# A change to a kernel

A Trainium2 kernel in raw Bass. Each change is traced through the code before it is run; then its result is given, and at the end why.

## The inputs

The reference program's inputs, by name, type and shape:

~~~text
x: float32 [64, 128, 256]
adj: int32 [64, 128, 128]
L0_gnn_ln1_g: float32 [256]
L0_gnn_ln1_b: float32 [256]
L0_gnn_ln2_g: float32 [256]
L0_gnn_ln2_b: float32 [256]
L0_gnn_wq: float32 [256, 256]
L0_gnn_bq: float32 [256]
L0_gnn_wk: float32 [256, 256]
L0_gnn_bk: float32 [256]
L0_gnn_wv: float32 [256, 256]
L0_gnn_bv: float32 [256]
L0_gnn_wo: float32 [256, 256]
L0_gnn_bo: float32 [256]
L0_gnn_w1: float32 [256, 1024]
L0_gnn_b1: float32 [1024]
L0_gnn_w2: float32 [1024, 256]
L0_gnn_b2: float32 [256]
L1_gnn_Wq: float32 [256, 256]
L1_gnn_Wk: float32 [256, 256]
L1_gnn_Wv: float32 [256, 256]
L1_gnn_Wo: float32 [256, 256]
L1_gnn_bo: float32 [256]
L1_gnn_gamma: float32 [256]
L1_gnn_beta: float32 [256]
~~~

## The kernel

This version passes the check below. Parts that the changes do not touch are left out, as marked.

~~~python
import concourse.bass as bass
from concourse import mybir
from contextlib import ExitStack
GRAPHS, NODES, D = 64, 128, 256
HEADS = 8
HD = D // HEADS
HIDDEN = 4 * D
PER = 4
GROUPS = GRAPHS // PER + 1
TOK = PER * NODES
KT = D // 128
HT = HIDDEN // 128
HPT = 128 // HD
WARM = 10
EPS = 1e-5
SCALE0 = 1.0 / float(HD) ** 0.5
SCALE1 = 1.0 / float(D) ** 0.5
MASKED = -1.0e30
SPLIT = {n: i + 1 for i, n in enumerate(("wk", "wq", "wv", "w1", "w2", "qk1", "vo1"))}
ALL = slice(None)
def size(g):
    return 2 if isinstance(g, int) and g in (0, GROUPS - 1) else PER
def pairs(g):
    return range(size(g) // 2)
def graph0(g):
    return 0 if isinstance(g, int) and g == 0 else PER * g - 2
def pair0(g):
    return 0 if isinstance(g, int) and g == 0 else 2 * g - 1
def ln0(g):
    return 0 if isinstance(g, int) and g == 0 else 13 * g - 6
def ln_end(g):
    return ln0(g) + 3 * size(g) + 1
def is_last(g):
    return isinstance(g, int) and g == GROUPS - 1
def toks(g):
    return slice(0, NODES * size(g))
def of_pair(q):
    return slice(2 * q, 2 * q + 2)
def build(nc, x, adj, ln1_g, ln1_b, ln2_g, ln2_b, wq, bq, wk, bk, wv, bv, wo, bo, w1, b1, w2, b2,
          wq1, wk1, wv1, wo1, bo1, gamma, beta, out):
    f32, f32r, i32 = mybir.dt.float32, mybir.dt.float32r, mybir.dt.int32
    ALU, ACT = mybir.AluOpType, mybir.ActivationFunctionType
    def group_of(t, inner, g):
        if isinstance(g, int) and g == 0:
            return t[0:2].rearrange(f"b {inner} -> n b {inner[-1]}")
        if isinstance(g, int) and g == GROUPS - 1:
            return t[GRAPHS - 2:GRAPHS].rearrange(f"b {inner} -> n b {inner[-1]}")
        return t[2:GRAPHS - 2].rearrange(f"(g b) {inner} -> g n b {inner[-1]}", b=PER)[g - 1]
    with ExitStack() as ctx:
        def sb(name, shape, dt=f32):
            return ctx.enter_context(nc.sbuf_tensor(name, shape, dt))
        def sem(name):
            return ctx.enter_context(nc.semaphore(name))
        def parts(name, shape):
            return sb(name + "_hi", shape, f32r), sb(name + "_lo", shape, f32r)
        wq_p, wk_p, wv_p = (parts(n, [128, KT, D]) for n in ("wq", "wk", "wv"))
        wo_p = parts("wo", [128, KT, D])
# ... lines 58 to 63 left out
        COLS = sum(k for _, _, k in vectors)
# ... lines 65 to 85 left out
        kT = sb("kT", [128, KT, TOK])
        v = sb("v", [128, PER, HEADS, HD])
        p_s = sb("p_s", [128, HPT, 4, NODES])
        neg_max = sb("neg_max", [128, HPT, 4])
        psum = sb("psum", [128, HPT, 4])
        rsum = sb("rsum", [128, HPT, 4])
        pT = sb("pT", [128, HPT, 4, NODES])
        avT = parts("avT", [128, 4, NODES])
        x1 = sb("x1", [128, PER, D])
        x1_b2 = sb("x1_b2", [128, PER, D])
        n2T = parts("n2T", [128, KT, TOK])
        hT = parts("hT", [128, HT, TOK])
        x2 = sb("x2", [128, PER, D])
        x2T_f = sb("x2T_f", [128, KT, TOK])
        x2T = parts("x2T", [128, KT, TOK])
        tT = sb("tT", [128, KT, TOK])
        vo = sb("vo", [128, PER, D])
        p1 = sb("p1", [128, PER, NODES])
        p1T = sb("p1T", [128, PER, NODES])
        neg_max1 = sb("neg_max1", [128, PER])
        sum1 = sb("sum1", [128, PER])
        rsum1 = sb("rsum1", [128, PER])
        y = sb("y", [128, PER, D])
        own = {"x2": xs[:, 0:2, :], "y": xs[:, 2:4, :], "x2T_f": qT, "x2T": nxT, "tT": kT, "vo": x_bo,
               "p1": adj_s, "p1T": bias0}
        usual = {"x2": x2, "y": y, "x2T_f": x2T_f, "x2T": x2T, "tT": tT, "vo": vo, "p1": p1, "p1T": p1T}
        def home(n, g):
            return (own if is_last(g) else usual)[n]
        def flat(t):
            return t.rearrange("p t n -> p (t n)")
        def square(t):
            return flat(t).rearrange("p (t n) -> p t n", t=KT)
        raw = {"wk": x1[:, 0:KT, :], "wq": x1[:, KT:2 * KT, :], "wv": square(pen1[:, :, :]),
               "wq1": x2[:, 0:KT, :], "wk1": x2[:, KT:2 * KT, :],
               "wv1": square(p1[:, :, :]), "wo1": square(p1T[:, :, :])}
        raw["wo"] = kT[:, :, 2 * NODES:]
        w1_raw = (flat(x2T_f[:, :, :]), flat(tT[:, :, :]))
        w2_raw = (y[:, :, :], vo[:, :, :])
        l1_T = {"wq1": x1_b2[:, 0:KT, :], "wk1": x1_b2[:, KT:2 * KT, :], "wv1": x2[:, 0:KT, :]}
        bv_cols = x1[:, KT, :].rearrange("p (t n) -> p t n", t=KT)
        lns = {n: dict(stats=sb(f"stats{n}", [128, PER, 6]), mv=sb(f"mv{n}", [128, PER, 2]),
                       ve=sb(f"ve{n}", [128, PER]), rstd=sb(f"rstd{n}", [128, PER])) for n in (1, 2, 3, 4)}
        def ln_of(n, g):
            return lns[4 if n == 3 and is_last(g) else n]
        bank = [ctx.enter_context(nc.psum_tensor(f"bank{i}", [128, 512], f32)) for i in range(8)]
        av_bank, wo_bank = 0, 1
        up_bank = (4, 5, 6, 7)
        down_bank = (4, 5)
        nx_bank, k_bank, q_bank, v_bank = (6, 7), (5, 6), (5, 4), (6, 5)
        x2_bank, t_bank, s1_bank, vo_bank = (7, 4), (7, 4), 5, (6, 7)
        p1_bank, av1_bank, n2_bank = 4, (6, 7), (6, 7)
        usual_banks = dict(up=up_bank, down=down_bank, n2=n2_bank, x2=x2_bank, t=t_bank, s1=s1_bank, vo=vo_bank,
                           p1=p1_bank, av1=av1_bank)
        own_banks = dict(up=(0, 1, 2, 3), down=(0,), n2=(2, 3), x2=(2, 3), t=(2, 3), s1=1, vo=(0,), p1=3, av1=(2,))
        l1_bank, l1_mm_bank = (5, 4, 5), (7, 5)
        def at(n, g):
            if n == "n2" and isinstance(g, int) and g == 0:
                return own_banks["n2"]
            return (own_banks if is_last(g) else usual_banks)[n]
        w_load = {n: sem(f"{n}_load") for n in ("wk", "wq", "wv", "wo", "w1", "w2", "l1")}
        vec_load, row_load, bo_load = sem("vec_load"), sem("row_load"), sem("bo_load")
# ... lines 147 to 157 left out
        pe_k, pe_q, pe_v = sem("pe_k"), sem("pe_q"), sem("pe_v")
        pe_s, pe_pT, pe_av, pe_wo = sem("pe_s"), sem("pe_pT"), sem("pe_av"), sem("pe_wo")
        pe_n2T = sem("pe_n2T")
        pe_up, pe_down = sem("pe_up"), sem("pe_down")
# ... lines 162 to 165 left out
        act_k, act_q, act_v = sem("act_k"), sem("act_q"), sem("act_v")
        act_p, act_pT = sem("act_p"), sem("act_pT")
        act_attn, act_wo, dve_wo = sem("act_attn"), sem("act_wo"), sem("dve_wo")
        act_n2T = sem("act_n2T")
# ... lines 170 to 176 left out
        dve_pT, dve_attn, dve_x1 = sem("dve_pT"), sem("dve_attn"), sem("dve_x1")
# ... lines 178 to 197 left out
            def load_x(g):
                if not (isinstance(g, int) and g <= 1):
                    sp.wait_ge(ln_dve[1], ln0(g))
                    sp.wait_ge(pool_xbo, g)
                sp.dma_start(xs[:, 0:size(g), :], group_of(x, "n d", g)).then_inc(x_load, 16)
            def load_adj(g):
                sp.wait_ge(pool_bias, g)
                sp.dma_start(adj_i[:, 0:size(g), :], group_of(adj, "n k", g)).then_inc(adj_load, 16)
            def load_weight(n, dst, src):
                sp.dma_start(dst, src.rearrange("(t p) n -> p t n", p=128)).then_inc(w_load[n], 16)
            def store(g):
                sp.wait_ge(pool_out, 2 * g + 2)
                sp.dma_start(group_of(out, "n d", g), y[:, 0:size(g), :]).then_inc(out_store, 16)
            def load_row(dst, src, signal):
                sp.dma_start(dst[:, :], src.rearrange("(a d) -> a d", a=1).to_broadcast([128, D])).then_inc(signal, 16)
# ... lines 213 to 250 left out
        def _(pe):
            mm, tr = nc.tensor.matmul, nc.tensor.transpose
            def mm3(out, a, b, first=True, last=True):
                (a_hi, a_lo), (b_hi, b_lo) = a, b
                mm(out, a_hi, b_hi, start=first, stop=False)
                mm(out, a_hi, b_lo, start=False, stop=False)
                return mm(out, a_lo, b_hi, start=False, stop=last)
            def both(p, *index):
                return [part[index] for part in p]
            def nodes(b):
                return slice(128 * b, 128 * b + 128)
            def row(b):
                return slice(D * (b % 2), D * (b % 2) + D)
            def vector_columns():
                pe.wait_ge(vec_load, VECS_ALL)
                pe.wait_ge(pool_ident, 2)
                tr(bank[4][:, 0:COLS], vec_rows[:, :], ident[0:COLS, 0:COLS]).then_inc(pe_cols, 1)
            def shift_columns(dst, w, b, cols_out):
                for m in range(cols_out):
                    for t in range(KT):
                        last = mm(dst[:, m:m + 1], w(t, m), b[:, t:t + 1], start=(t == 0), stop=(t == KT - 1))
                return last
            def shifts_kq():
                pe.wait_ge(dve_cols, 1)
                for i, n in enumerate(("wk", "wq")):
                    pe.wait_ge(w_load[n], 16)
                    last = shift_columns(bank[2][:, KT * i:KT * i + KT], lambda t, m: raw[n][:, t, nodes(m)],
                                         cols["ln1_b"], KT)
                last.then_inc(pe_shift, 1)
            def shift_v():
                pe.wait_ge(w_load["wv"], 16)
                shift_columns(bank[5][:, 0:KT], lambda t, m: raw["wv"][:, t, nodes(m)],
                              cols["ln1_b"], KT).then_inc(pe_shift, 1)
            def shift_bo():
                pe.wait_ge(dve_shift, 6)
                pe.wait_ge(w_load["wo"], 16)
                for t in range(KT):
                    last = mm(bank[4][:, 0:D], bv_cols[:, t, :], raw["wo"][:, t, :], start=(t == 0), stop=(t == KT - 1))
                last.then_inc(pe_shift, 1)
            def shifts_up():
                pe.wait_ge(w_load["w1"], 32)
                shift_columns(bank[7], lambda t, m: w1_raw[t][:, nodes(m)], cols["ln2_b"], HT).then_inc(pe_shift, 1)
            def warm(k):
                for _ in range(k):
                    mm(bank[0][:, 0:128], ident[:, :], ident[:, :], start=True, stop=True)
# ... lines 296 to 316 left out
            def norm_transpose(g):
# ... lines 318 to 321 left out
                for t in range(KT):
                    for b in range(size(g)):
                        last = tr(bank[nx_bank[t]][:, nodes(b)], nx[:, b, 128 * t:128 * t + 128], ident[:, :])
                    last.then_inc(pe_nxT, 1)
            def project_k(g, m):
                if isinstance(g, int) and g <= 2:
                    if g == 1:
                        pe.wait_ge(dve_nxT, 4)
                        pe.wait_ge(act_l1, 2)
                    elif g == 2:
                        pe.wait_ge(dve_lo, SPLIT["vo1"])
                if m == 1 and not (isinstance(g, int) and g <= 1):
                    pe.wait_ge(act_v, pair0(g) + 1)
                for t in range(KT):
                    last = mm3(bank[k_bank[m]][:, toks(g)], both(wk_p, ALL, t, nodes(m)), both(nxT, ALL, t, toks(g)),
                               t == 0, t == KT - 1)
                last.then_inc(pe_k, 1)
            def project_q(g, m, B=False):
# ... lines 340 to 343 left out
                for t in range(KT):
                    last = mm3(bank[q_bank[m]][:, toks(g)], both(wq_p, ALL, t, nodes(m)), both(nxT, ALL, t, toks(g)),
                               t == 0, t == KT - 1)
                last.then_inc(pe_q, 1)
            def project_v(g, q):
                if q == 0:
                    pe.wait_ge(dve_nxT, 2 * g + 2)
                for b in (2 * q, 2 * q + 1):
                    for t in range(KT):
                        last = mm3(bank[v_bank[q]][:, row(b)], both(nxT, ALL, t, nodes(b)), both(wv_p, ALL, t),
                                   t == 0, t == KT - 1)
                last.then_inc(pe_v, 1)
            def scores(g, q):
                if q == 0:
                    pe.wait_ge(act_k, 2 * g + 2)
                    pe.wait_ge(act_q, 2 * g + 2)
                pe.wait_ge(dve_x1, pair0(g) + q)
                if isinstance(g, int) and g == 1:
                    pe.wait_ge(dve_n2T, 2)
                for place in range(4):
                    b, t = 2 * q + place // 2, place % 2
                    for r in range(HPT):
                        part = slice(HD * r, HD * r + HD)
                        last = mm(bank[r][:, nodes(place)], qT[part, t, nodes(b)], kT[part, t, nodes(b)],
                                  start=True, stop=True, tile_position=(HD * r, 0))
                last.then_inc(pe_s, 1)
            def p_transpose(g, q):
                for r in range(HPT):
                    pe.wait_ge(dve_p, 4 * (pair0(g) + q) + r + 1)
                    for place in range(4):
                        last = tr(bank[r][:, nodes(place)], p_s[:, r, place, :], ident[:, :])
                    last.then_inc(pe_pT, 1)
            def attend(g, q):
                pe.wait_ge(act_pT, 2 * (pair0(g) + q) + 2)
                pe.wait_ge(dve_pT, 2 * (pair0(g) + q) + 2)
                pe.wait_ge(act_v, pair0(g) + q + 1)
                for place in range(4):
                    b, t = 2 * q + place // 2, place % 2
                    for r in range(HPT):
                        last = mm(bank[av_bank][HD * r:HD * r + HD, nodes(place)], v[:, b, HPT * t + r, :],
                                  pT[:, r, place, :], start=True, stop=True, tile_position=(0, HD * r))
                last.then_inc(pe_av, 1)
            def out_project(g, q):
                if isinstance(g, int) and g == 0:
                    pe.wait_ge(dve_wo, 1)
                pe.wait_ge(dve_attn, pair0(g) + q + 1)
                for b in range(2):
                    for t in range(KT):
                        last = mm3(bank[wo_bank][:, row(b)], both(avT, ALL, 2 * b + t), both(wo_p, ALL, t),
                                   t == 0, t == KT - 1)
                last.then_inc(pe_wo, 1)
            def n2_transpose(g, P, B):
                if P:
                    pe.wait_ge(act_k, 2 * g + 4)
                if B:
                    pe.wait_ge(act_t, g)
                pe.wait_ge(ln_dve[2], ln_end(g))
                for t in range(KT):
                    for b in range(size(g)):
                        last = tr(bank[at("n2", g)[t]][:, nodes(b)], nx[:, b, 128 * t:128 * t + 128], ident[:, :])
                    last.then_inc(pe_n2T, 1)
            def mlp_up(g, j, A):
                if j == 0:
                    pe.wait_ge(dve_n2T, 2 * g + 2)
                if is_last(g):
                    if j >= 4:
                        pe.wait_ge(dve_h, HT * g + j - 3)
                elif j == 0:
                    pe.wait_ge(act_p1T, g)
                elif j == 1 and A:
                    pe.wait_ge(act_v, pair0(g + 1) + size(g + 1) // 2)
                elif j == 2:
                    pe.wait_ge(dve_y, graph0(g) - 2 if not isinstance(g, int) or g > 1 else graph0(g))
                elif j == 3:
                    pe.wait_ge(dve_y, graph0(g))
                elif j >= 4:
                    pe.wait_ge(dve_h, HT * g + j - 3)
                for t in range(KT):
                    last = mm3(bank[at("up", g)[j % 4]][:, toks(g)], both(w1_p, ALL, t, nodes(j)), both(n2T, ALL, t, toks(g)),
                               t == 0, t == KT - 1)
                last.then_inc(pe_up, 1)
            def mlp_down(g, q):
                if q == 0:
                    pe.wait_ge(dve_h, HT * g + 5)
                for b in (2 * q, 2 * q + 1):
                    for j in range(HT):
                        if b == 0:
                            pe.wait_ge(dve_h, HT * g + j + 1)
                        last = mm3(bank[at("down", g)[q]][:, row(b)], both(hT, ALL, j, nodes(b)), both(w2_p, ALL, j),
                                   j == 0, j == HT - 1)
                last.then_inc(pe_down, 1)
            def x2_transpose(g):
                pe.wait_ge(dve_x2, pair0(g) + size(g) // 2)
                for t in range(KT):
                    for b in range(size(g)):
                        last = tr(bank[at("x2", g)[t]][:, nodes(b)], home("x2", g)[:, b, 128 * t:128 * t + 128], ident[:, :])
                    last.then_inc(pe_x2T, 1)
# ... lines 441 to 458 left out
            def vo_project(g, q, A):
# ... lines 460 to 463 left out
                for b in (2 * q, 2 * q + 1):
                    for t in range(KT):
                        last = mm3(bank[at("vo", g)[q]][:, row(b)], both(home("x2T", g), ALL, t, nodes(b)), both(vo1_p, ALL, t),
                                   t == 0, t == KT - 1)
                last.then_inc(pe_vo, 1)
            def p1_transpose(g):
                pe.wait_ge(act_p1, graph0(g) + size(g))
                for b in range(size(g)):
                    last = tr(bank[at("p1", g)][:, nodes(b)], home("p1", g)[:, b, :], ident[:, :])
                last.then_inc(pe_p1T, 1)
            def attend1(g):
# ... lines 475 to 478 left out
                for q in pairs(g):
                    for b in (2 * q, 2 * q + 1):
                        last = mm(bank[at("av1", g)[q]][:, row(b)], home("p1T", g)[:, b, :], home("vo", g)[:, b, :], start=True, stop=True)
                    last.then_inc(pe_av1, 1)
            def turn(gp, ga, gb):
                P, A, B = gp is not None, ga is not None, gb is not None
                A2 = A and size(ga) > 2
                first = isinstance(gb, int) and gb == 0
                if first:
                    pe.wait_ge(dve_lo, SPLIT["w1"])
                for j in range(4):
                    if first and j == 3:
                        pe.wait_ge(dve_lo, SPLIT["qk1"])
                    mlp_up(gb, j, A)
                if A:
                    p_transpose(ga, 0)
                if B:
                    mlp_up(gb, 4, A)
                if A:
                    attend(ga, 0)
                if B:
                    mlp_up(gb, 5, A)
                if B:
                    mlp_up(gb, 6, A)
                if A:
                    out_project(ga, 0)
                if B:
                    mlp_up(gb, 7, A)
                if A2:
                    scores(ga, 1)
                if first:
                    l1_product(1)
                    pe.wait_ge(dve_lo, SPLIT["w2"])
                mlp_down(gb, 0)
                if P:
                    norm_transpose(gp)
                if B and size(gb) > 2:
                    mlp_down(gb, 1)
                if A2:
                    p_transpose(ga, 1)
                if P:
                    project_v(gp, 0)
                if A2:
                    attend(ga, 1)
                if B:
                    x2_transpose(gb)
                if P:
                    project_k(gp, 0)
                if A2:
                    out_project(ga, 1)
                if P:
                    project_k(gp, 1)
                if B:
                    t_project(gb)
                if P:
                    project_q(gp, 0)
                    project_q(gp, 1, B)
                if A:
                    n2_transpose(ga, P, B)
                if B:
                    scores1(gb, P)
                if P:
# ... lines 541 to 551 left out
            def last_turn(ga, gb):
                for j in range(4):
                    mlp_up(gb, j, True)
                p_transpose(ga, 0)
                mlp_up(gb, 4, True)
                attend(ga, 0)
                mlp_up(gb, 5, True)
                mlp_up(gb, 6, True)
                out_project(ga, 0)
                mlp_up(gb, 7, True)
                mlp_down(gb, 0)
                n2_transpose(ga, False, False)
# ... lines 564 to 624 left out
        def _(act):
            run = nc.scalar.activation
            for n, src, k in vectors[:4]:
                act.dma_start(vec_rows[first_col[n]:first_col[n] + k, :], src.rearrange("(t p) -> t p", p=128)).then_inc(vec_load, 16)
            def identity(dst, src, **kw):
                return run(dst, src, ACT.Identity, **kw)
            def high(n, w, gain=None):
                act.wait_ge(w_load[n], 16)
                for t in range(KT):
                    last = run(w[0][:, t, :], raw[n][:, t, :], ACT.Copy, scale=gain[:, t:t + 1])
                last.then_inc(act_hi, 1)
            def high_w1():
                act.wait_ge(w_load["w1"], 32)
                for t in range(KT):
                    last = run(w1_p[0][:, t, :], w1_raw[t], ACT.Copy, scale=cols["ln2_g"][:, t:t + 1])
                last.then_inc(act_hi, 1)
            def high_w2():
                act.wait_ge(w_load["w2"], 32)
                for i in range(2):
                    last = run(w2_p[0][:, 4 * i:4 * i + 4, :], w2_raw[i], ACT.Copy)
                last.then_inc(act_hi, 1)
            def layer1_high(k):
                w, scale = ((qk1_p, SCALE1), (vo1_p, 1.0))[k]
                act.wait_ge(pe_l1_mm, 1 + k)
                run(w[0][:, :, :], bank[l1_mm_bank[k]][:, :].rearrange("p (m d) -> p m d", m=KT), ACT.Copy,
                    scale=scale).then_inc(act_hi, 1)
            def l1_copy(i, n):
                act.wait_ge(pe_l1, 1 + i)
                run(l1_T[n], bank[l1_bank[i]][:, :].rearrange("p (c d) -> p c d", c=KT), ACT.Identity).then_inc(act_l1, 1)
            def nxT_copy(g):
                for t in range(KT):
                    act.wait_ge(pe_nxT, 2 * g + t + 1)
                    identity(nxT[0][:, t, toks(g)], bank[nx_bank[t]][:, toks(g)]).then_inc(act_nxT, 1)
            def k_copy(g, t):
                act.wait_ge(pe_k, 2 * g + t + 1)
                if t == 0:
                    act.wait_ge(pe_s, pair0(g))
                run(kT[:, t, toks(g)], bank[k_bank[t]][:, toks(g)], ACT.Identity, bias=cols["bk"][:, t:t + 1]).then_inc(act_k, 1)
            def q_copy(g, t):
                act.wait_ge(pe_q, 2 * g + t + 1)
                run(qT[:, t, toks(g)], bank[q_bank[t]][:, toks(g)], ACT.Identity, bias=cols["bq"][:, t:t + 1]).then_inc(act_q, 1)
            def v_copy(g, q):
                act.wait_ge(pe_v, pair0(g) + q + 1)
                act.wait_ge(pe_av, pair0(g) - 1 if q == 0 and not (isinstance(g, int) and g < 2) else pair0(g))
                identity(v[:, of_pair(q), :, :],
                         bank[v_bank[q]][:, :].rearrange("p (b h d) -> p b h d", b=2, h=HEADS)).then_inc(act_v, 1)
            def exps(g, q, r):
                act.wait_ge(dve_s, 4 * (pair0(g) + q) + r + 1)
                for place in range(4):
                    last = run(bank[r][:, NODES * place:NODES * place + NODES], p_s[:, r, place, :], ACT.Exp, scale=-1.0,
                               bias=neg_max[:, r, place:place + 1], accum_out=psum[:, r, place:place + 1])
                last.then_inc(act_p, 1)
            def pT_copy(g, q, r):
                act.wait_ge(pe_pT, 4 * (pair0(g) + q) + r + 1)
                run(pT[:, r, :, :], bank[r][:, :].rearrange("p (h n) -> p h n", h=4), ACT.Identity).then_inc(act_pT, 1)
            def high_wo():
                act.wait_ge(w_load["wo"], 16)
                run(wo_p[0][:, :, :], raw["wo"], ACT.Copy).then_inc(act_wo, 1)
            def attn_high(g, q):
                act.wait_ge(pe_av, pair0(g) + q + 1)
                act.wait_ge(pe_wo, pair0(g) + q)
                identity(avT[0][:, :, :], bank[av_bank][:, :].rearrange("p (h n) -> p h n", h=4)).then_inc(act_attn, 1)
            def n2T_copy(g):
                for t in range(KT):
                    act.wait_ge(pe_n2T, 2 * g + t + 1)
                    identity(n2T[0][:, t, toks(g)], bank[at("n2", g)[t]][:, toks(g)]).then_inc(act_n2T, 1)
            def gelu(g, j):
                act.wait_ge(pe_up, HT * g + j + 1)
                h = bank[at("up", g)[j % 4]][:, toks(g)]
                run(h, h, ACT.Gelu, bias=cols["b1"][:, j:j + 1]).then_inc(act_h, 1)
                act.wait_ge(act_h, HT * g + j + 1)
                act.wait_ge(pe_down, pair0(g))
                identity(hT[0][:, j, toks(g)], h).then_inc(act_h_hi, 1)
            def x2T_copy(g):
                for t in range(KT):
                    act.wait_ge(pe_x2T, 2 * g + t + 1)
                    identity(home("x2T_f", g)[:, t, toks(g)], bank[at("x2", g)[t]][:, toks(g)]).then_inc(act_x2T, 1)
            def x2T_high(g):
                for t in range(KT):
                    act.wait_ge(act_x2T, 2 * g + t + 1)
                    identity(home("x2T", g)[0][:, t, toks(g)], home("x2T_f", g)[:, t, toks(g)]).then_inc(act_x2T_hi, 1)
            def t_copy(g):
                act.wait_ge(pe_t, 2 * g + 1)
                run(home("tT", g)[:, 0, toks(g)], bank[at("t", g)[0]][:, toks(g)], ACT.Identity).then_inc(act_t, 1)
            def exps1(g):
                act.wait_ge(dve_s1, g + 1)
                act.wait_ge(dve_r1, g)
                for b in range(size(g)):
                    p = home("p1", g)[:, b, :]
                    run(p, p, ACT.Exp, scale=-1.0, bias=neg_max1[:, b:b + 1],
                        accum_out=sum1[:, b:b + 1]).then_inc(act_p1, 1)
            def vo_copy(g, q=0):
                act.wait_ge(pe_vo, pair0(g) + q + 1)
                run(home("vo", g)[:, of_pair(q), :], bank[at("vo", g)[q]][:, :].rearrange("p (b d) -> p b d", b=2), ACT.Identity).then_inc(act_vo, 1)
            def p1T_copy(g):
                act.wait_ge(pe_p1T, g + 1)
                run(home("p1T", g)[:, 0:size(g), :], bank[at("p1", g)][:, toks(g)].rearrange("p (b n) -> p b n", b=size(g)),
                    ACT.Identity).then_inc(act_p1T, 1)
            def turn(gp, ga, gb):
                P, A, B = gp is not None, ga is not None, gb is not None
                A2 = A and size(ga) > 2
                if B:
                    run(probe[:, :], minus_half[:, 0:1], ACT.Gelu)
                    gelu(gb, 0)
                    gelu(gb, 1)
                if A:
                    pT_copy(ga, 0, 0)
                    pT_copy(ga, 0, 2)
                if B:
                    for j in range(2, 5):
                        gelu(gb, j)
                if A:
                    attn_high(ga, 0)
                if B:
                    for j in range(5, HT):
                        gelu(gb, j)
                    run(probe[:, :], minus_half[:, 0:1], ACT.Exp)
                if isinstance(gb, int) and gb == 0:
                    layer1_high(1)
                if A2:
                    for r in range(HPT):
                        exps(ga, 1, r)
                if P:
                    nxT_copy(gp)
                if A2:
                    pT_copy(ga, 1, 0)
                    pT_copy(ga, 1, 2)
                if P:
                    v_copy(gp, 0)
                if A2:
                    attn_high(ga, 1)
                if B:
                    x2T_copy(gb)
                    x2T_high(gb)
                if P:
                    k_copy(gp, 0)
                    k_copy(gp, 1)
                if B:
                    t_copy(gb)
                if P:
                    q_copy(gp, 0)
                    q_copy(gp, 1)
                if A:
# ... lines 768 to 781 left out
            def last_turn(ga, gb):
                run(probe[:, :], minus_half[:, 0:1], ACT.Gelu)
                gelu(gb, 0)
                gelu(gb, 1)
                pT_copy(ga, 0, 0)
                pT_copy(ga, 0, 2)
                for j in range(2, 5):
                    gelu(gb, j)
                attn_high(ga, 0)
                for j in range(5, HT):
                    gelu(gb, j)
                n2T_copy(ga)
# ... lines 794 to 855 left out
        def _(dve):
            V = nc.vector
            V.memset(minus_half[:, :], -0.5).then_inc(dve_half, 1)
            def low(dst, src, hi, gain=None):
                if gain is None:
                    return V.tensor_tensor(dst, src, hi.bitcast(f32), ALU.subtract)
                return V.scalar_tensor_tensor(out=dst, in0=src, scalar=gain, in1=hi.bitcast(f32),
                                              op0=ALU.mult, op1=ALU.subtract)
            def shifts_kq():
                dve.wait_ge(pe_shift, 1)
                V.tensor_tensor(cols["bk"], bank[2][:, 0:KT], cols["bk"], ALU.add).then_inc(dve_shift, 1)
                V.tensor_tensor(cols["bq"], bank[2][:, KT:2 * KT], cols["bq"], ALU.add).then_inc(dve_shift, 1)
                dve.wait_ge(dve_shift, 3)
                V.tensor_scalar(cols["bq"], cols["bq"], SCALE0, None, ALU.mult).then_inc(dve_shift, 1)
            def shift_v():
                dve.wait_ge(pe_shift, 2)
                V.tensor_tensor(cols["bv"], bank[5][:, 0:KT], cols["bv"], ALU.add).then_inc(dve_shift, 1)
                dve.wait_ge(dve_shift, 5)
                dve.wait_ge(dve_lo, SPLIT["wq"])
                V.tensor_copy(bv_cols, cols["bv"][:, :, None].to_broadcast([128, KT, 128])).then_inc(dve_shift, 1)
            def shift_bo():
                dve.wait_ge(pe_shift, 3)
                dve.wait_ge(bo_load, 16)
                V.tensor_tensor(rows["bo"][:, :], bank[4][:, 0:D], rows["bo"][:, :], ALU.add).then_inc(dve_shift, 1)
            def shifts_up():
                dve.wait_ge(pe_shift, 4)
                V.tensor_tensor(cols["b1"], bank[7][:, 0:HT], cols["b1"], ALU.add).then_inc(dve_shift, 1)
            def low_weight(n, w, gain):
                dve.wait_ge(act_hi, SPLIT[n])
                for t in range(KT):
                    last = low(w[1][:, t, :], raw[n][:, t, :], w[0][:, t, :], gain[:, t:t + 1])
                last.then_inc(dve_lo, 1)
            def low_w1(t):
                dve.wait_ge(act_hi, SPLIT["w1"])
                last = low(w1_p[1][:, t, :], w1_raw[t], w1_p[0][:, t, :], cols["ln2_g"][:, t:t + 1])
                if t == KT - 1:
                    last.then_inc(dve_lo, 1)
            def low_w2(i):
                dve.wait_ge(act_hi, SPLIT["w2"])
                last = low(w2_p[1][:, 4 * i:4 * i + 4, :], w2_raw[i], w2_p[0][:, 4 * i:4 * i + 4, :])
                if i == 1:
                    last.then_inc(dve_lo, 1)
            def l1_copy(i, n):
                dve.wait_ge(pe_l1, 1 + i)
                V.tensor_copy(l1_T[n], bank[l1_bank[i]][:, :].rearrange("p (c d) -> p c d", c=KT)).then_inc(dve_l1, 1)
            def l1_low(k, n, w, scale):
                dve.wait_ge(act_hi, SPLIT[n])
                low(w[1][:, :, :], bank[l1_mm_bank[k]][:, :].rearrange("p (m d) -> p m d", m=KT), w[0][:, :, :],
                    scale).then_inc(dve_lo, 1)
            def sums(n, g, src, graphs):
                for b in graphs:
                    V.bn_stats(ln_of(n, g)["stats"][:, b, :], src[:, b, :]).then_inc(ln_dve[n], 1)
            def moments(n, g):
                t, s, k = ln_of(n, g), ln_dve[n], size(g)
                dve.wait_ge(s, ln0(g) + k)
                dve.sem_inc(stand_dve, 1)
                for b in range(k):
                    V.bn_aggr(t["mv"][:, b, :], t["stats"][:, b, :]).then_inc(s, 1)
                dve.wait_ge(s, ln0(g) + 2 * k)
                dve.wait_ge(ln_pool[n], g)
                V.tensor_scalar(t["ve"][:, 0:k], t["mv"][:, 0:k, 1], EPS, None, ALU.add).then_inc(s, 1)
# ... lines 917 to 923 left out
            def x_of(g):
                return x_bo if isinstance(g, int) and g == 0 else xs
            def sums1(g):
                if isinstance(g, int) and g == 0:
                    dve.wait_ge(x0_load, 16)
                else:
                    dve.wait_ge(x_load, 16 * g)
                sums(1, g, x_of(g), range(size(g)))
            def norm1(g):
                if not (isinstance(g, int) and g < 2):
                    dve.wait_ge(pe_n2T, 2 * g - 2)
                normed(1, g, x_of(g), nx)
            def nxT_low(g):
                for t in range(KT):
                    dve.wait_ge(act_nxT, 2 * g + t + 1)
                    low(nxT[1][:, t, toks(g)], bank[nx_bank[t]][:, toks(g)], nxT[0][:, t, toks(g)]).then_inc(dve_nxT, 1)
            def biased(g, q, r):
                dve.wait_ge(pe_s, pair0(g) + q + 1)
                if q == 0 and r == 0:
                    dve.wait_ge(pool_bias, g + 1)
                dve.sem_inc(stand_dve, 1)
                for place in range(4):
                    last = V.tensor_tensor_reduce(
                        p_s[:, r, place, :], bank[r][:, NODES * place:NODES * place + NODES],
                        bias0[:, 2 * q + place // 2, :], -1.0, -3.0 * MASKED, ALU.add, ALU.min, neg_max[:, r, place:place + 1])
                last.then_inc(dve_s, 1)
            def divided(g, q, r):
                count = 4 * (pair0(g) + q) + r + 1
                dve.wait_ge(act_p, count)
                V.reciprocal(rsum[:, r, :], psum[:, r, :]).then_inc(dve_r, 1)
                dve.wait_ge(dve_r, count)
                V.tensor_tensor(p_s[:, r, :, :], bank[r][:, :].rearrange("p (h n) -> p h n", h=4),
                                rsum[:, r, :, None].to_broadcast([128, 4, NODES]), ALU.mult).then_inc(dve_p, 1)
            def pT_copy(g, q, r):
                dve.wait_ge(pe_pT, 4 * (pair0(g) + q) + r + 1)
                V.tensor_copy(pT[:, r, :, :], bank[r][:, :].rearrange("p (h n) -> p h n", h=4)).then_inc(dve_pT, 1)
            def low_wo():
                dve.wait_ge(act_wo, 1)
                low(wo_p[1][:, :, :], raw["wo"], wo_p[0][:, :, :]).then_inc(dve_wo, 1)
            def attn_low(g, q):
                dve.wait_ge(act_attn, pair0(g) + q + 1)
                low(avT[1][:, :, :], bank[av_bank][:, :].rearrange("p (h n) -> p h n", h=4),
                    avT[0][:, :, :]).then_inc(dve_attn, 1)
            def residual1(g, q, B):
                dve.wait_ge(pe_wo, pair0(g) + q + 1)
                if q == 0:
                    dve.wait_ge(pool_xbo, g + 1)
                    if B:
                        dve.wait_ge(pool_x1b, g)
                V.tensor_tensor(x1[:, of_pair(q), :], bank[wo_bank][:, :].rearrange("p (b d) -> p b d", b=2),
                                x_bo[:, of_pair(q), :], ALU.add).then_inc(dve_x1, 1)
            def sums2(g, q):
                dve.wait_ge(dve_x1, pair0(g) + q + 1)
                dve.sem_inc(stand_dve, 1)
                sums(2, g, x1, (2 * q, 2 * q + 1))
            def norm2(g):
                normed(2, g, x1, nx)
            def n2T_low(g):
                for t in range(KT):
                    dve.wait_ge(act_n2T, 2 * g + t + 1)
                    low(n2T[1][:, t, toks(g)], bank[at("n2", g)[t]][:, toks(g)], n2T[0][:, t, toks(g)]).then_inc(dve_n2T, 1)
            def h_low(g, j):
                dve.wait_ge(act_h_hi, HT * g + j + 1)
                low(hT[1][:, j, toks(g)], bank[at("up", g)[j % 4]][:, toks(g)], hT[0][:, j, toks(g)]).then_inc(dve_h, 1)
            def residual2(g, q):
                dve.wait_ge(pe_down, pair0(g) + q + 1)
                if q == 0:
                    dve.wait_ge(pool_x1b, g + 1)
                    if not is_last(g):
                        dve.wait_ge(dve_y, graph0(g))
                V.tensor_tensor(home("x2", g)[:, of_pair(q), :], bank[at("down", g)[q]][:, :].rearrange("p (b d) -> p b d", b=2),
                                x1_b2[:, of_pair(q), :], ALU.add).then_inc(dve_x2, 1)
            def x2T_low(g):
                for t in range(KT):
                    dve.wait_ge(act_x2T_hi, 2 * g + t + 1)
                    x_p = home("x2T", g)
                    low(x_p[1][:, t, toks(g)], bank[at("x2", g)[t]][:, toks(g)], x_p[0][:, t, toks(g)]).then_inc(dve_x2T, 1)
            def t_copy(g):
                dve.wait_ge(pe_t, 2 * g + 2)
                V.tensor_copy(home("tT", g)[:, 1, toks(g)], bank[at("t", g)[1]][:, toks(g)]).then_inc(dve_t, 1)
# ... lines 1004 to 1011 left out
            def vo_copy(g, q=1):
                dve.wait_ge(pe_vo, pair0(g) + q + 1)
                V.tensor_copy(vo[:, of_pair(q), :], bank[at("vo", g)[q]][:, :].rearrange("p (b d) -> p b d", b=2)).then_inc(dve_vo, 1)
            def inverse_sums1(g):
                dve.wait_ge(act_p1, graph0(g) + size(g))
                V.reciprocal(rsum1[:, 0:size(g)], sum1[:, 0:size(g)]).then_inc(dve_r1, 1)
# ... lines 1018 to 1028 left out
            def sums3(g):
                dve.wait_ge(dve_y, graph0(g) + size(g))
                dve.sem_inc(stand_dve, 1)
                sums(3, g, home("y", g), range(size(g)))
            def norm3(g):
                normed(3, g, home("y", g), home("y", g))
# ... lines 1035 to 1048 left out
            def turn(gp, ga, gb, gc):
                P, A, B, C = gp is not None, ga is not None, gb is not None, gc is not None
                A2 = A and size(ga) > 2
                if C:
                    sums3(gc)
                if B:
                    h_low(gb, 0)
                if A:
                    pT_copy(ga, 0, 1)
                    pT_copy(ga, 0, 3)
                if C:
                    moments(3, gc)
                if B:
                    h_low(gb, 1)
                if B:
                    h_low(gb, 2)
                if P:
                    sums1(gp)
                if A:
                    attn_low(ga, 0)
                if B:
                    h_low(gb, 3)
                if P:
                    moments(1, gp)
                if C:
                    norm3(gc)
                if A:
                    residual1(ga, 0, B)
                if B:
                    for j in range(4, HT):
                        h_low(gb, j)
                if A2:
                    biased(ga, 1, 0)
                if P:
                    norm1(gp)
                if A:
                    sums2(ga, 0)
                    if not A2:
                        moments(2, ga)
                if A2:
                    biased(ga, 1, 1)
                    biased(ga, 1, 2)
                    biased(ga, 1, 3)
                    if isinstance(gb, int) and gb == 0:
                        l1_low(1, "vo1", vo1_p, 1.0)
                    divided(ga, 1, 0)
                if B:
                    residual2(gb, 0)
                if A2:
                    divided(ga, 1, 1)
                    divided(ga, 1, 2)
                    divided(ga, 1, 3)
                if P:
                    nxT_low(gp)
                if B and size(gb) > 2:
                    residual2(gb, 1)
                if A2:
                    pT_copy(ga, 1, 1)
                    pT_copy(ga, 1, 3)
                    attn_low(ga, 1)
                if B:
                    x2T_low(gb)
                if A2:
                    residual1(ga, 1, B)
                if A2:
                    sums2(ga, 1)
                    moments(2, ga)
                if A and B:
                    norm2(ga)
                if B:
                    t_copy(gb)
                if A:
                    n2T_low(ga)
                if B:
                    biased1(gb)
                if P:
# ... lines 1125 to 1142 left out
            def last_turn(ga, gb, gc):
# ... lines 1144 to 1146 left out
                pT_copy(ga, 0, 3)
                moments(3, gc)
                h_low(gb, 1)
                h_low(gb, 2)
# ... lines 1151 to 1243 left out
        def _(pool):
            P = nc.gpsimd
# ... lines 1246 to 1249 left out
            def row_of(n, k):
                return rows[n][:, None, :].to_broadcast([128, k, D])
            def rstd(n, g):
                k = size(g)
                pool.wait_ge(ln_dve[n], ln0(g) + 2 * k + 1)
                t = ln_of(n, g)
                P.tensor_tensor(t["rstd"][:, 0:k], t["ve"][:, 0:k], minus_half[:, 0:k], ALU.pow).then_inc(ln_pool[n], 1)
# ... lines 1257 to 1273 left out
            def bias(g):
                k = size(g)
                pool.wait_ge(dve_s, 4 * pair0(g))
                pool.wait_ge(pool_pen0, g + 1)
                pool.wait_ge(pool_edge, 2 * g + 2)
                P.tensor_tensor(bias0[:, 0:k, :], adj_s[:, 0:k, :], pen0[:, 0:k, :], ALU.add).then_inc(pool_bias, 1)
            def mask1(g):
                k = size(g)
                pool.wait_ge(dve_s1, g)
                pool.wait_ge(pool_adj_f, g + 1)
                pool.sem_inc(stand_pool, 1)
                P.tensor_scalar(pen1[:, 0:k, :], adj_f[:, 0:k, :], 0.0, MASKED, ALU.is_equal, ALU.mult).then_inc(pool_pen1, 1)
            def move_up(g):
                k = size(g)
                pool.wait_ge(pool_adj, g + 1)
                pool.wait_ge(pool_pen1, g)
                pool.sem_inc(stand_pool, 1)
                P.tensor_copy(adj_f[:, 0:k, :], adj_g[:, 0:k, :]).then_inc(pool_adj_f, 1)
            def first_x_plus_bo():
                pool.wait_ge(ln_dve[1], ln_end(0))
                pool.wait_ge(dve_shift, 7)
                P.tensor_tensor(x_bo[:, 0:2, :], x_bo[:, 0:2, :], row_of("bo", 2), ALU.add).then_inc(pool_xbo, 1)
            def x_plus_bo(g):
                k = size(g)
                pool.wait_ge(x_load, 16 * g)
                pool.wait_ge(dve_x1, pair0(g))
                P.tensor_tensor(x_bo[:, 0:k, :], xs[:, 0:k, :], row_of("bo", k), ALU.add).then_inc(pool_xbo, 1)
            def x1_plus_b2(g):
                k = size(g)
                pool.wait_ge(dve_x1, pair0(g) + k // 2)
                if isinstance(g, int) and g == 0:
                    pool.wait_ge(row_load, ROWS_ALL)
                    pool.wait_ge(pe_l1_mm, 1)
                else:
                    pool.wait_ge(dve_x2, pair0(g))
                P.tensor_tensor(x1_b2[:, 0:k, :], x1[:, 0:k, :], row_of("b2", k), ALU.add).then_inc(pool_x1b, 1)
            def x2_plus_bo(g):
                k = size(g)
                pool.wait_ge(pe_x2T, 2 * g + 2)
                x = home("x2", g)
                P.tensor_tensor(x[:, 0:k, :], x[:, 0:k, :], row_of("bo1", k), ALU.add).then_inc(pool_x2b, 1)
            def gain(g, graphs):
                pool.wait_ge(ln_dve[3], ln_end(g) - size(g) + graphs)
                o = home("y", g)
                P.tensor_tensor(o[:, 0:graphs, :], o[:, 0:graphs, :], row_of("gamma", graphs), ALU.mult).then_inc(pool_out, 1)
            def offset(g, graphs):
                pool.wait_ge(pool_out, 2 * g + 1)
                o = home("y", g)
                P.tensor_tensor(o[:, 0:graphs, :], o[:, 0:graphs, :], row_of("beta", graphs), ALU.add).then_inc(pool_out, 1)
            def turn(gp, ga, gb, gc):
                P, A, B, C = gp is not None, ga is not None, gb is not None, gc is not None
# ... lines 1325 to 1384 left out
_INS = ['x', 'adj', 'L0_gnn_ln1_g', 'L0_gnn_ln1_b', 'L0_gnn_ln2_g', 'L0_gnn_ln2_b', 'L0_gnn_wq', 'L0_gnn_bq',
# ... lines 1386 to 1388 left out
def kernel(**inputs):
# ... lines 1390 to 1395 left out
    for name in _INS:
        a = _np.ascontiguousarray(inputs[name])
        arrays[f"in_{name}"] = a
        args.append(nc.dram_tensor(f"in_{name}", a.shape, _mybir.dt.from_np(a.dtype), kind="ExternalInput").ap())
    args.append(nc.dram_tensor("out_0", (GRAPHS, NODES, D), _mybir.dt.float32, kind="ExternalOutput").ap())
# ... lines 1401 to 1404 left out
~~~

## The check

Each version is built for the chip and then run in the instruction-level simulator with its race detector on. The run must end, and the outputs must be finite and agree with the reference within bounds. A version can fail by a data race, a semaphore race, a deadlock, NaN or inf, wrong values, a read of memory that it has not written, or a refusal by the build. The simulator fills memory that was never written with NaN and refuses most reads of bytes that still belong to an earlier tile. The race detector takes semaphore waits and drains, with what follows from them, as order. Queue order serves between TensorE's matmuls and transposes, except in the row-tile case below; on another engine it does not order a compute instruction's write after an earlier compute instruction's read, whatever the distance. It also counts as data races, when nothing orders them, two engines on one PSUM bank and 32-partition quadrant, reads included; two matmuls from different row tiles of one tiling mode into one bank and quadrant; and two Pool instructions in which different Q7 cores both read or both write the same 16 partitions, the cores being counted from each operand's start partition. A wait on an engine's compute instruction covers its earlier compute instructions. Most reads of SBUF or PSUM bytes last written under another tensor's name are refused, padding included.

## Change 1, to the kernel above

~~~diff
--- before.py
+++ after.py
@@ -109,6 +109,8 @@
         own = {"x2": xs[:, 0:2, :], "y": xs[:, 2:4, :], "x2T_f": qT, "x2T": nxT, "tT": kT, "vo": x_bo,
                "p1": adj_s, "p1T": bias0}
         usual = {"x2": x2, "y": y, "x2T_f": x2T_f, "x2T": x2T, "tT": tT, "vo": vo, "p1": p1, "p1T": p1T}
+        pT_of = (pT, p_s)
+        avT_of = ([a[:, :, :] for a in avT], [h[:, 0, :].rearrange("p (h n) -> p h n", h=4) for h in hT])
         def home(n, g):
             return (own if is_last(g) else usual)[n]
         def flat(t):
@@ -128,7 +130,7 @@
         def ln_of(n, g):
             return lns[4 if n == 3 and is_last(g) else n]
         bank = [ctx.enter_context(nc.psum_tensor(f"bank{i}", [128, 512], f32)) for i in range(8)]
-        av_bank, wo_bank = 0, 1
+        av_bank, wo_bank = (0, 2), (1, 3)
         up_bank = (4, 5, 6, 7)
         down_bank = (4, 5)
         nx_bank, k_bank, q_bank, v_bank = (6, 7), (5, 6), (5, 4), (6, 5)
@@ -357,7 +359,11 @@
                 if q == 0:
                     pe.wait_ge(act_k, 2 * g + 2)
                     pe.wait_ge(act_q, 2 * g + 2)
-                pe.wait_ge(dve_x1, pair0(g) + q)
+                if q == 0:
+                    pe.wait_ge(dve_x1, pair0(g))
+                else:
+                    pe.wait_ge(act_pT, 2 * pair0(g) + 2)
+                    pe.wait_ge(dve_pT, 2 * pair0(g) + 2)
                 if isinstance(g, int) and g == 1:
                     pe.wait_ge(dve_n2T, 2)
                 for place in range(4):
@@ -380,8 +386,8 @@
                 for place in range(4):
                     b, t = 2 * q + place // 2, place % 2
                     for r in range(HPT):
-                        last = mm(bank[av_bank][HD * r:HD * r + HD, nodes(place)], v[:, b, HPT * t + r, :],
-                                  pT[:, r, place, :], start=True, stop=True, tile_position=(0, HD * r))
+                        last = mm(bank[av_bank[q]][HD * r:HD * r + HD, nodes(place)], v[:, b, HPT * t + r, :],
+                                  pT_of[q][:, r, place, :], start=True, stop=True, tile_position=(0, HD * r))
                 last.then_inc(pe_av, 1)
             def out_project(g, q):
                 if isinstance(g, int) and g == 0:
@@ -389,7 +395,7 @@
                 pe.wait_ge(dve_attn, pair0(g) + q + 1)
                 for b in range(2):
                     for t in range(KT):
-                        last = mm3(bank[wo_bank][:, row(b)], both(avT, ALL, 2 * b + t), both(wo_p, ALL, t),
+                        last = mm3(bank[wo_bank[q]][:, row(b)], both(avT_of[q], ALL, 2 * b + t), both(wo_p, ALL, t),
                                    t == 0, t == KT - 1)
                 last.then_inc(pe_wo, 1)
             def n2_transpose(g, P, B):
@@ -494,14 +500,10 @@
                     p_transpose(ga, 0)
                 if B:
                     mlp_up(gb, 4, A)
-                if A:
-                    attend(ga, 0)
                 if B:
                     mlp_up(gb, 5, A)
                 if B:
                     mlp_up(gb, 6, A)
-                if A:
-                    out_project(ga, 0)
                 if B:
                     mlp_up(gb, 7, A)
                 if A2:
@@ -519,12 +521,15 @@
                 if P:
                     project_v(gp, 0)
                 if A2:
+                    pe.wait_ge(act_pT, 2 * pair0(ga) + 3)
+                    attend(ga, 0)
                     attend(ga, 1)
                 if B:
                     x2_transpose(gb)
                 if P:
                     project_k(gp, 0)
                 if A2:
+                    out_project(ga, 0)
                     out_project(ga, 1)
                 if P:
                     project_k(gp, 1)
@@ -676,14 +681,14 @@
                 last.then_inc(act_p, 1)
             def pT_copy(g, q, r):
                 act.wait_ge(pe_pT, 4 * (pair0(g) + q) + r + 1)
-                run(pT[:, r, :, :], bank[r][:, :].rearrange("p (h n) -> p h n", h=4), ACT.Identity).then_inc(act_pT, 1)
+                run(pT_of[q][:, r, :, :], bank[r][:, :].rearrange("p (h n) -> p h n", h=4), ACT.Identity).then_inc(act_pT, 1)
             def high_wo():
                 act.wait_ge(w_load["wo"], 16)
                 run(wo_p[0][:, :, :], raw["wo"], ACT.Copy).then_inc(act_wo, 1)
             def attn_high(g, q):
                 act.wait_ge(pe_av, pair0(g) + q + 1)
-                act.wait_ge(pe_wo, pair0(g) + q)
-                identity(avT[0][:, :, :], bank[av_bank][:, :].rearrange("p (h n) -> p h n", h=4)).then_inc(act_attn, 1)
+                act.wait_ge(pe_wo, pair0(g))
+                identity(avT_of[q][0], bank[av_bank[q]][:, :].rearrange("p (h n) -> p h n", h=4)).then_inc(act_attn, 1)
             def n2T_copy(g):
                 for t in range(KT):
                     act.wait_ge(pe_n2T, 2 * g + t + 1)
@@ -731,12 +736,7 @@
                     pT_copy(ga, 0, 0)
                     pT_copy(ga, 0, 2)
                 if B:
-                    for j in range(2, 5):
-                        gelu(gb, j)
-                if A:
-                    attn_high(ga, 0)
-                if B:
-                    for j in range(5, HT):
+                    for j in range(2, HT):
                         gelu(gb, j)
                     run(probe[:, :], minus_half[:, 0:1], ACT.Exp)
                 if isinstance(gb, int) and gb == 0:
@@ -749,10 +749,11 @@
                 if A2:
                     pT_copy(ga, 1, 0)
                     pT_copy(ga, 1, 2)
+                if A2:
+                    attn_high(ga, 0)
+                    attn_high(ga, 1)
                 if P:
                     v_copy(gp, 0)
-                if A2:
-                    attn_high(ga, 1)
                 if B:
                     x2T_copy(gb)
                     x2T_high(gb)
@@ -941,6 +942,7 @@
                 dve.wait_ge(pe_s, pair0(g) + q + 1)
                 if q == 0 and r == 0:
                     dve.wait_ge(pool_bias, g + 1)
+                    dve.wait_ge(pe_av, pair0(g))
                 dve.sem_inc(stand_dve, 1)
                 for place in range(4):
                     last = V.tensor_tensor_reduce(
@@ -956,21 +958,21 @@
                                 rsum[:, r, :, None].to_broadcast([128, 4, NODES]), ALU.mult).then_inc(dve_p, 1)
             def pT_copy(g, q, r):
                 dve.wait_ge(pe_pT, 4 * (pair0(g) + q) + r + 1)
-                V.tensor_copy(pT[:, r, :, :], bank[r][:, :].rearrange("p (h n) -> p h n", h=4)).then_inc(dve_pT, 1)
+                V.tensor_copy(pT_of[q][:, r, :, :], bank[r][:, :].rearrange("p (h n) -> p h n", h=4)).then_inc(dve_pT, 1)
             def low_wo():
                 dve.wait_ge(act_wo, 1)
                 low(wo_p[1][:, :, :], raw["wo"], wo_p[0][:, :, :]).then_inc(dve_wo, 1)
             def attn_low(g, q):
                 dve.wait_ge(act_attn, pair0(g) + q + 1)
-                low(avT[1][:, :, :], bank[av_bank][:, :].rearrange("p (h n) -> p h n", h=4),
-                    avT[0][:, :, :]).then_inc(dve_attn, 1)
+                low(avT_of[q][1], bank[av_bank[q]][:, :].rearrange("p (h n) -> p h n", h=4),
+                    avT_of[q][0]).then_inc(dve_attn, 1)
             def residual1(g, q, B):
                 dve.wait_ge(pe_wo, pair0(g) + q + 1)
                 if q == 0:
                     dve.wait_ge(pool_xbo, g + 1)
                     if B:
                         dve.wait_ge(pool_x1b, g)
-                V.tensor_tensor(x1[:, of_pair(q), :], bank[wo_bank][:, :].rearrange("p (b d) -> p b d", b=2),
+                V.tensor_tensor(x1[:, of_pair(q), :], bank[wo_bank[q]][:, :].rearrange("p (b d) -> p b d", b=2),
                                 x_bo[:, of_pair(q), :], ALU.add).then_inc(dve_x1, 1)
             def sums2(g, q):
                 dve.wait_ge(dve_x1, pair0(g) + q + 1)
@@ -1064,16 +1066,12 @@
                     h_low(gb, 2)
                 if P:
                     sums1(gp)
-                if A:
-                    attn_low(ga, 0)
                 if B:
                     h_low(gb, 3)
                 if P:
                     moments(1, gp)
                 if C:
                     norm3(gc)
-                if A:
-                    residual1(ga, 0, B)
                 if B:
                     for j in range(4, HT):
                         h_low(gb, j)
@@ -1081,10 +1079,6 @@
                     biased(ga, 1, 0)
                 if P:
                     norm1(gp)
-                if A:
-                    sums2(ga, 0)
-                    if not A2:
-                        moments(2, ga)
                 if A2:
                     biased(ga, 1, 1)
                     biased(ga, 1, 2)
@@ -1105,10 +1099,13 @@
                 if A2:
                     pT_copy(ga, 1, 1)
                     pT_copy(ga, 1, 3)
+                    attn_low(ga, 0)
                     attn_low(ga, 1)
                 if B:
                     x2T_low(gb)
                 if A2:
+                    residual1(ga, 0, B)
+                    sums2(ga, 0)
                     residual1(ga, 1, B)
                 if A2:
                     sums2(ga, 1)
~~~

### Trace

**Step 1. Hunks in order.**
- New `pT_of = (pT, p_s)` and `avT_of`: pair 1 uses `p_s` for the transposed weights and slot j=0 of `hT` hi/lo, viewed as 4×128.
- `av_bank` becomes (0, 2) and `wo_bank` becomes (1, 3).
- `scores`: q=0 keeps the `dve_x1` wait; q=1 waits on `act_pT` and `dve_pT` at 2·pair0+2.
- `attend` and `out_project` index bank and buffer by q.
- PE `turn`: `attend(ga,0)` and `out_project(ga,0)` move beside their pair-1 twins, with an `act_pT` ≥ 2·pair0+3 wait.
- ACT: `pT_copy` goes by q, `attn_high` waits `pe_wo` ≥ pair0(g), and both `attn_high` calls precede `v_copy(gp,0)`.
- `biased`: new wait `pe_av` ≥ pair0(g).
- DVE: `attn_low(ga,0)`, `residual1(ga,0)`, `sums2(ga,0)` move late; `moments(2, ga)` for a two-graph group goes.

**Step 2. Operands.** `hT` hi is [128, 8, 512], so `h[:, 0, :]` is [128, 512] and splits into 4×128. dtype f32r matches `avT`. `both(avT_of[q], ALL, 2*b+t)` indexes an AP with fewer indices than dims; `group_of` also does this on an AP with `[g - 1]`, and `raw["wk"][:, t, nodes(m)]` puts an integer index on an AP. `p_s` and `pT` are both f32 [128, 4, 4, 128]. `low` calls `.bitcast(f32)` on an AP, as it did with `avT[0][:, :, :]`. The views keep their parent tensor's name, and no space is added.

**Step 3. Does a two-graph group lose its attention?** PE `turn` calls `mlp_up(gb, j, A)` and `mlp_down(gb, 0)` with no guard, so gb is always a group there. By the pipeline's shape gb=0 goes with ga=1 and gb=14 with ga=15, all of size 4; ga=16 belongs to `last_turn`, which still prints `attend(ga, 0)` and `out_project(ga, 0)`. Group 0 has its attention before the turns, in left-out lines. The removed `moments` branch concerns size 2 only. The callers are not printed, so this rests on the unguarded calls.

**Step 4. `scores(ga,1)` without `dve_x1`.** Take ga=2, pair0=3. It overwrites banks 0..3. Their last readers are the pair-0 `pT_copy` calls, r=0,2 on ACT and r=1,3 on DVE. The waits are `act_pT` ≥ 8 and `dve_pT` ≥ 8, and each engine's count before pair 3 is 6, so both copies on both engines are finished. The row tiles of `scores` follow full-array transposes into the same banks, where PE order might not serve, but those transposes are behind the same waits. Banks 0 and 1 hold no attention result of pair 0 at that time, as it is computed later.

**Step 5. Does `attend(ga,0)` collide in bank 0?** After `p_transpose(ga,1)`, ACT reads bank 0 in `pT_copy(ga,1,0)`, which raises `act_pT` to 9 = 2·3+3. The added wait is exactly that. DVE's `divided` read of bank 0 lies behind `dve_p`. `attend(ga,1)` writes bank 2: it waits `act_pT` ≥ 2·4+2 = 10 and `dve_pT` ≥ 10, so all four copies are over. `out_project` then takes banks 1 and 3, whose DVE readers finished before that `dve_pT` value. ACT `attn_high(ga,0)` on bank 0 runs beside PE on bank 2; those are different banks.

**Step 6. Next use of these banks.** `scores(gp,0)` waits `dve_x1` ≥ pair0(gp) = 5, which is `residual1(2,1)`. That is later on DVE than both `attn_low` calls and `residual1(2,0)`, and `attn_low` waited on `act_attn`. Banks 0..3 are free for both readers.

**Step 7. `p_s` as pair 1's pT.** `pT_copy(g,1,r)` writes `p_s[:, r]` after `pe_pT` for that r; the transposes still running read other r. `attend(g,1)` reads it; its next writer is `biased(gp,0,0)`, with `pe_av` ≥ pair0(gp), both pairs of ga. r=1..3 follow on DVE. For g=0 the wait is for 0. For g=1 it is 1, and `scores(1,0)` already needs `dve_x1` ≥ 1, hence `attend(0,0)`: no cycle. `biased(ga,1,0)` follows `pe_s`, later on PE than `p_transpose(ga,0)`. ACT's write follows `divided` through `dve_p` and `pe_pT`.

**Step 8. `pT` for pair 0, now read later.** The next writer is `pT_copy(ga+1,0,r)`, after `pe_pT` of the next turn. That is later in TensorE order than `attend(ga,0)`, and matmuls complete in program order.

**Step 9. `hT` slot 0: can the MLP still need it?** `attn_high(ga,1)` writes hi after `pe_av` ≥ pair0+2. On PE, `attend(ga,1)` comes after `mlp_down(gb,0)` and `mlp_down(gb,1)`, so both reads of `hT` are done; DVE's `h_low` reads precede them through `dve_h`. `attn_low(ga,1)` writes lo after `act_attn`, inheriting that. Next, `gelu(gb+1,0)` writes hi after `pe_up`, whose `mlp_up` follows `out_project(ga,1)`, itself behind `dve_attn`. `h_low(gb+1,0)` comes after `act_h_hi`. With gb=0 only 256 columns were written by the MLP, but `attn_high` fills all 512 before `out_project` reads them.

**Step 10. `avT` and the weaker `pe_wo` wait.** Pair 0 writes `avT` after `pe_wo` ≥ pair0(g), so the previous group's projections are done. Pair 1 writes another buffer and needs no more than step 9 gave.

**Step 11. `v`.** `v_copy(gp,0)` waits `pe_av` ≥ pair0(gp)−1 = pair0(ga)+1, which is `attend(ga,0)`, the last reader of `v[:, 0:2]`. `v_copy(gp,1)` needs both attends.

**Step 12. Cycles.** PE: `p_transpose(ga,1)`, `project_v(gp,0)`, both attends, `x2_transpose`, `project_k(gp,0)`, both out-projections, `project_k(gp,1)`. ACT: `nxT_copy`, pair-1 copies, both `attn_high`, `v_copy`, x2T. DVE: `nxT_low`, `residual2(gb,1)`, copies, both `attn_low`, `x2T_low`, then residuals. `project_k(gp,1)` waits `act_v`; ACT gets there after the attends, already issued. `x2T_low` needs `x2_transpose`, issued before the projections. `residual1(ga,0)` needs `pe_wo`, whose projection needs only `attn_low`. Nothing circles. `t_project`, `project_q` and Pool's turn are partly left out.

**Step 13. Waits gone from earlier places.** On DVE the `pool_x1b` ≥ ga wait moved with `residual1`; `residual2(gb,0)` demands the same value at gb+1. `x1` pair 0 is rewritten later, still after `pool_x1b` and after `pe_wo`, and PE had waited for the previous `ln_dve[2]` end in `n2_transpose`. The `ln_dve[2]` counts keep their order: 2, 2, then moments. `x1_plus_b2` and `x_plus_bo` wait for both `dve_x1` increments anyway. `norm2(ga)` writes `nx` after `nxT_low(gp)`, which followed PE's reads.

**Step 14. Last group.** `biased(16,0,0)` waits `pe_av` ≥ 31. In `last_turn`, `attend(16,0)` writes bank 0 after `act_pT` ≥ 64, and `n2_transpose(16)` takes banks 2 and 3 behind `ln_dve[2]`, after the copies. `hT` slot 0 was released before `gelu(15,0)`.

**Step 15. Weighing.** No printed line yields a fault. The riskiest new access is `attn_high(ga,1)` into `hT`, closed by `act.wait_ge(pe_av, pair0(g) + q + 1)` with the attend placed after `mlp_down(gb, 1)`. What remains is the left-out turn tails and prologue. The forecast is a pass.

Verdict before the run: it passes the check (chance of passing: 84 in 100).

### Result

The version passed the check.

## Why change 1 passed

A near version failed with a data race:

~~~text
PsumBankConflict: PSUM bank conflict (core 0): PE WRITE(bank0) and the earlier Activation READ(bank0) both use PSUM bank 0, partitions 0-31, and nothing orders them: the earlier instruction is Activation instruction #111 and engine PE is only synchronized with Activation instructions through #110.
Prior Instruction I-2886 : ACT Activation wait:S[pe_pT]>=9 out=[dt.float32@p_s_set:[[2048, 128], [1, 512]]] in=[dt.float32@bank0_set:[[512, 128], [1, 512]], 0, 1, 0] func=ActivationFunctionType.Identity  update:S[act_pT]++1
[cut]
~~~

From that version to this one:

~~~diff
--- before.py
+++ after.py
@@ -522,4 +522,5 @@
                     project_v(gp, 0)
                 if A2:
+                    pe.wait_ge(act_pT, 2 * pair0(ga) + 3)
                     attend(ga, 0)
                     attend(ga, 1)
~~~

The easiest place to break is bank 0 in the middle of PE's `turn`. `attend(ga, 0)` now comes after `p_transpose(ga, 1)`, so it writes `bank[av_bank[0]]`, bank 0, just after ACT was handed that bank to read in `pT_copy(ga, 1, 0)`.

Inside `attend` with q=0 the waits on the copies are `act_pT` and `dve_pT` ≥ 2·pair0+2, which cover only pair 0's copies; the third wait, on `act_v`, is for `v`. The added `pe.wait_ge(act_pT, 2 * pair0(ga) + 3)` covers the first pair-1 copy, the one that reads bank 0.

The near version lacks only that line. Its message names an Activation that waits `pe_pT` ≥ 9, writes `p_s` and reads bank 0. That is g=1, q=1, r=0: 4·(1+1)+0+1 = 9. PE was synchronized with ACT only through #110, and this reader is #111. For ga=1 `attend` asked for 4 and the new line asks for 5. That the PE write is `attend(1, 0)` is likely, since the message prints only "PE WRITE(bank0)".

The deciding rule, two engines unordered on one bank and quadrant, comes from the check and the message. The Trainium skill's PSUM page gives the same hazard for overlapping accesses on trn2; the near version on a chip is not run. Bank 2 is held by `attend(ga, 1)`, whose q=1 waits cover all four copies.

The trace in hindsight. The forecast was right. Step 5 decided it: it put the ACT read of bank 0 before the moved `attend(ga, 0)` and closed it with the added wait, 9 = 2·3+3 for ga=2. For ga=1, the near message's case, the same formula gives 5. Step 3 inferred from unguarded calls that `turn` never gets a two-graph ga; the pass agrees with that. Step 12 (cycles) and step 14 (the last group) leaned on partly left-out turns; the pass settles for the simulator that no hang or reported race sits there. The operand doubt in step 2, an AP with fewer indices than dimensions, is settled by the build.

To carry over. When matmuls that write a PSUM bank are moved past a later transpose whose result another engine copies out of that same bank, recompute the semaphore count their wait must reach so that it includes that newer copy, not only the copies of the matmuls' own inputs.
